# A change to a kernel

A Trainium2 kernel in raw Bass. Each change is traced through the code before it is run; then its result is given, and at the end why.

## The inputs

From the reference program:

~~~python
kernel_name = 'mk_adj_ffn_d2_adj_r2_ed9d74'
~~~

The reference program's inputs, by name, type and shape:

~~~text
x: float32 [16, 512, 128]
adj: float32 [16, 512, 512]
L0_gnn_W: float32 [128, 128]
L0_gnn_b: float32 [128]
L0_ffn_weight: float32 [128, 128]
L0_ffn_bias: float32 [128]
L1_gnn_w_se: float32 [3, 128]
L1_gnn_b_se: float32 [3]
L1_gnn_conv1_w: float32 [128, 128, 1]
L1_gnn_bn1_g: float32 [128]
L1_gnn_bn1_b: float32 [128]
L1_gnn_bn1_m: float32 [128]
L1_gnn_bn1_v: float32 [128]
L1_gnn_conv2_w: float32 [128, 128, 17]
L1_gnn_bn2_g: float32 [128]
L1_gnn_bn2_b: float32 [128]
L1_gnn_bn2_m: float32 [128]
L1_gnn_bn2_v: float32 [128]
L1_gnn_w_msg: float32 [128, 128]
L1_gnn_b_msg: float32 [128]
L1_gnn_w_ih: float32 [384, 256]
L1_gnn_b_ih: float32 [384]
L1_gnn_w_hh: float32 [384, 128]
L1_gnn_b_hh: float32 [384]
L1_ffn_ln_w: float32 [128]
L1_ffn_ln_b: float32 [128]
L1_ffn_W: float32 [128, 128]
L1_ffn_b: float32 [128]
~~~

## The kernel

This version passes the check below. Parts that the changes do not touch are left out, as marked.

~~~python
from contextlib import ExitStack
import concourse.bass as bass
from concourse import mybir
F32 = mybir.dt.float32
BF16 = mybir.dt.bfloat16
F32R = mybir.dt.float32r
ALU = mybir.AluOpType
ACT = mybir.ActivationFunctionType
AX_X = mybir.AxisListType.X
P = 128
B, N, C = 16, 512, 128
NT = N // P
TAPS = 17
HALO = TAPS // 2
EPS = 1e-5
ITERS = 30
STEP = 0.01
GT = 8
GROUPS = B * NT // GT
GN = GT * P
NSE = 3
QUAD = 32
KD = 3 * QUAD + 3 * NSE
HALF = P // 2
LAG_S = 2
LAG_V = 3
LAG_P = 4
LAG_A = 5
LAG_T = 6
ACT_TILES = (1, 1, 1, 1, 1, 1, 1, 1)
DVE_TILES = (2, 2, 2, 2, 2, 2, 2, 2)
EARLY = 6
def wait(eng, sem, count):
    if not isinstance(count, int) or count > 0:
        eng.wait_ge(sem, count)
def settle(eng, passed):
    eng.sem_inc(passed, 1)
def tiles(ap):
    return ap.rearrange("p (t c) -> p t c", c=C)
def spread(col, n, width):
    return col.rearrange("p (t o) -> p t o", o=1).broadcast_to([P, n, width])
def build(nc, x, adj, w0, b0, wf, bf, w_se, b_se, conv1_w, bn1, conv2_w, bn2, w_msg, b_msg,
          w_ih, b_ih, w_hh, b_hh, ln_w, ln_b, w1, b1, out):
    with ExitStack() as ctx:
        def sb(name, shape, dt=F32):
            return ctx.enter_context(nc.sbuf_tensor(name, shape, dt))
        def sem(name):
            return ctx.enter_context(nc.semaphore(name))
# ... lines 49 to 59 left out
        def sba(name, shape, dt=F32):
            return phase_a.enter_context(nc.sbuf_tensor(name, shape, dt))
        def split(name, shape):
            return sba(name + "_h", shape, F32R), sba(name + "_l", shape, F32R)
        work = sba("work", [P, 20 * N])
        def piece(first, count):
            return work[:, first * N:(first + count) * N]
        adj_in = [piece(4 * p, 4).rearrange("p (t m) -> p t m", m=N) for p in range(2)]
        adj_t = [piece(8 + 4 * p, 4).rearrange("p (t n) -> p t n", n=N) for p in range(2)]
# ... lines 69 to 73 left out
        NSPLIT = TAPS + 10
        wt = split("wt", [P, NSPLIT, C])
        W0, WF, MSG = range(3)
        w_full = sba("w_full", [P, 3, C])
        wse = split("wse", [P, 4, QUAD])
        gates = sba("gates", [P, 4 * N])
        gate_r, gate_z, gh_n, n_pre = (gates[:, N * j:N * j + N] for j in range(4))
# ... lines 81 to 88 left out
        bmsg_row = sba("bmsg_row", [P, C])
        emb_vec = sba("emb_vec", [KD, 8])
        ln_stat = sba("ln_stat", [P, 4, NT, 3])
        ln_ve = sba("ln_ve", [P, 4, NT])
# ... lines 93 to 103 left out
        h_pad = split("h_pad", [P, N + 2 * HALO])
        emb_m = sba("emb_m", [KD, N], F32R)
        emb_n = sba("emb_n", [KD, N], F32R)
        emb_f = [[sba(f"emb_f{w}{k}", [KD, N]) for k in range(2)] for w in range(2)]
        msg_pre = sba("msg_pre", [P, NT, C])
        msg_tok = sba("msg_tok", [P, NT, C])
        conv_pre = sba("conv_pre", [P, N])
        x_conv = split("x_conv", [P, N])
# ... lines 112 to 121 left out
        psum = ctx.enter_context(nc.psum_tensor("psum", [P, 8, N], F32))
        bank = [psum[:, i, :] for i in range(8)]
        TURN_A, TURN_B, TURN_X, TOK, CONV, CHAN, DIST_A, DIST_B = range(8)
# ... lines 125 to 169 left out
        s_emb_v = sem("s_emb_v")
        s_emb_hi = sem("s_emb_hi")
        s_emb_lo = sem("s_emb_lo")
        s_msg = sem("s_msg")
        s_msg_pre = sem("s_msg_pre")
        s_msg_tok = sem("s_msg_tok")
        s_conv2 = sem("s_conv2")
        s_conv_pre = sem("s_conv_pre")
# ... lines 178 to 182 left out
        s_edge_v = sem("s_edge_v")
        s_nmp = sem("s_nmp")
        s_x_nmp = sem("s_x_nmp")
        s_x_nmp_lo = sem("s_x_nmp_lo")
# ... lines 187 to 215 left out
        s_passed_sp = sem("s_passed_sp")
        s_passed_pool = sem("s_passed_pool")
        s_passed_dve = sem("s_passed_dve")
        block = ctx.enter_context(nc.Block())
        def graph(b):
            return bass.ds(b * NT, NT)
# ... lines 222 to 224 left out
        def col(v):
            return v.rearrange("(p o) -> p o", o=1)
# ... lines 227 to 230 left out
        EMB_BIAS = [(1, 0, 1.0), (1, 2, 1.0), (3, 2, 1.0), (5, 0, 2.0), (5, 1, 1.0), (7, 1, 1.0)]
        EMB_CONST = [(0, 0, 1.0), (0, 2, 1.0), (1, 1, -1.0), (2, 2, 1.0), (3, 0, 1.0), (3, 1, 1.0),
                     (4, 0, 2.0), (4, 1, 1.0), (5, 2, -1.0), (6, 1, 1.0), (7, 0, 1.0), (7, 2, 1.0)]
        NSMALL = len(small) + 4
# ... lines 235 to 240 left out
        NWEIGHTS = len(weights)
        FILLS = 8
        def embedding():
            at = 3 * C
            return bank[CONV + (FILLS - 2) % 4][:, at:at + NSE].rearrange("p (q t i) -> p q t i", q=1, t=1) \
                .broadcast_to([P, 4, 3, NSE])
        def parts_se(k):
            return wse[k][:, :, 0:3 * NSE].rearrange("p q (t i) -> p q t i", i=NSE)
        def steps(eng, step):
            step(None, 0, None, 0)
            step(None, 1, 0, 1)
            for b in range(2):
                step(b, b % 2, b + 1, b + 2)
            with eng.Fori(1, B // 2 - 1) as i:
                for p in range(2):
                    step(i * 2 + p, p, i * 2 + (p + 1), i * 2 + (p + 2))
            step(B - 2, 0, B - 1, None)
            step(B - 1, 1, None, None)
            step(B, 0, None, None)
        def slots(eng, slot):
            for k in range(EARLY, GROUPS):
                slot(0, k)
            with eng.Fori(1, ITERS) as it:
                for k in range(GROUPS):
                    slot(it, k)
            for k in range(GROUPS):
                slot(ITERS, k)
        def loaded(c, q):
            return (c + 2 - q) * 16
        def later(b):
            return b is not None and not (isinstance(b, int) and b == 0)
        def exists(b):
            return b is not None and not (isinstance(b, int) and b == B)
        def dve_norms(it, j):
            return it * sum(n > 0 for n in DVE_TILES) + sum(n > 0 for n in DVE_TILES[:j])
        def ends(b, last):
            return isinstance(b, int) and b == last
        def earlier(it, k, lag):
            if k >= lag:
                if isinstance(it, int) and it == ITERS:
                    return None
                return it, k - lag, it * GROUPS + (k - lag)
            if isinstance(it, int) and it == 0:
                return None
            return it - 1, k - lag + GROUPS, (it - 1) * GROUPS + (k - lag + GROUPS)
        @block.sync
        def _(sp):
            def load(b, p):
                wait(sp, s_adj_turned, 4 * (b - 1))
                settle(sp, s_passed_sp)
                wait(sp, s_deg, 3 * (b - 1))
                settle(sp, s_passed_sp)
                sp.dma_start(adj_in[p], adj_dram[b]).then_inc(s_in[p], 16)
                sp.dma_start(x_tok[:, graph(b), :], x_dram[b]).then_inc(s_in[p], 16)
# ... lines 295 to 309 left out
            for k in range(GROUPS):
                sp.wait_ge(f_out, k + 1)
                sp.dma_start(out_dram[:, GT * k:GT * k + GT, :], y_all[:, GT * k:GT * k + GT, :]).then_inc(s_store, 16)
            sp.wait_ge(s_store, 16 * GROUPS)
        @block.gpsimd
        def _(pool):
            pool.wait_ge(s_const, 1)
            pool.affine_select(out=ident[:], in_=ident[:], compare_op=ALU.is_equal, fill=0.0, base=0,
                               pattern=[[-1, P]], channel_multiplier=1).then_inc(s_ident, 1)
            def vectors():
                def pair(c):
                    return bcol[:, c:c + 2]
                count = [0]
                def link(ins):
                    count[0] += 1
                    ins.then_inc(s_chain, 1)
                    pool.wait_ge(s_chain, count[0])
                pool.wait_ge(s_small, 16 * NSMALL)
                link(pool.tensor_scalar(pair(T0), pair(V1), 1.0, EPS, ALU.mult, ALU.add))
                link(pool.tensor_tensor(pair(S0), pair(T0), half_neg[:, 0:2], ALU.pow))
                link(pool.tensor_tensor(pair(SC1), pair(S0), pair(G1), ALU.mult))
                link(pool.tensor_tensor(pair(U0), pair(M1), pair(SC1), ALU.mult))
                pool.tensor_tensor(pair(SH1), pair(BE1), pair(U0), ALU.subtract)
                link(pool.tensor_tensor(pair(S0), pair(BR), pair(HR), ALU.add))
                pool.tensor_scalar(pair(RZB), pair(S0), 0.5, None, ALU.mult)
                pool.tensor_scalar(bcol[:, HNB:HNB + 1], bcol[:, HN:HN + 1], 0.5, None, ALU.mult).then_inc(s_vectors, 1)
            def rstd(w, n):
                pool.wait_ge(s_stat[w], n + 1)
                settle(pool, s_passed_pool)
                pool.tensor_scalar(ln_ve[:, w, :], ln_stat[:, w, :, 2], 1.0 / C, EPS, ALU.mult, ALU.add).then_inc(s_rs[w], 1)
                pool.wait_ge(s_rs[w], 2 * n + 1)
                pool.tensor_tensor(ln_rs[:, w, :], ln_ve[:, w, :], half_neg[:, 0:NT], ALU.pow).then_inc(s_rs[w], 1)
            def edges(b, p, mt):
                pool.wait_ge(s_exp, 4 * b + mt + 1)
                pool.tensor_tensor(edge[:, mt, :], edge[:, mt, :], adj_t[p][:, mt, :], ALU.mult).then_inc(s_edge_p, 1)
            def slot(it, k):
                before = earlier(it, k, LAG_P)
                if before is None:
                    return
                _, j, s = before
                pool.wait_ge(f_v, s + 1)
                wait(pool, f_norm_act, s - 3)
                pool.tensor_tensor(f_rs[:, j % 4, :], f_var[:, j % 2, :], half_neg[:, 0:GT], ALU.pow).then_inc(f_pow, 1)
                pool.wait_ge(f_pow, s + 1)
                wait(pool, f_turn, s - 3)
                t = GT - ACT_TILES[j] - DVE_TILES[j]
                pool.tensor_tensor(tiles(h_ring[j % 4])[:, 0:t, :], tiles(g_ring[j])[:, 0:t, :],
                                   spread(f_rs[:, j % 4, 0:t], t, C), ALU.mult).then_inc(f_norm, 1)
            def step(b, p, c, d):
                l1 = exists(b)
                if l1:
                    for w in range(2):
                        pool.wait_ge(s_emb_sg, 2 * b + w + 1)
                        pool.tensor_tensor(emb_f[w][0][:], emb_f[w][0][:], emb_f[w][1][:], ALU.mult).then_inc(s_emb_v, 1)
                    pool.wait_ge(s_msg_pre, b + 1)
                    wait(pool, s_nmp, b)
                    settle(pool, s_passed_pool)
                    pool.tensor_scalar(msg_tok[:], msg_pre[:], 0.0, None, ALU.max).then_inc(s_msg_tok, 1)
                if b is None:
                    rstd(0, d)
                if c is not None:
                    rstd(1, c)
                if b is None and c is not None:
                    vectors()
                if l1:
                    edges(b, p, 0)
                if ends(b, B):
                    slot(0, 4)
                if later(b):
                    rstd(3, b - 1)
                if ends(b, B):
                    slot(0, 5)
                if l1:
                    edges(b, p, 2)
                if c is not None:
                    rstd(2, c)
                if l1:
                    pool.wait_ge(s_x_conv, 2 * b + 2)
                    wait(pool, s_z_ps, b)
                    pool.tensor_tensor(x_conv[1][:], conv_pre[:], x_conv[0][:].bitcast(F32), ALU.subtract).then_inc(s_x_conv_lo, 1)
                if d is not None:
                    if b is not None:
                        rstd(0, d)
                    pool.wait_ge(s_deg, 3 * d + 3)
                    wait(pool, s_x1, d)
                    pool.tensor_tensor(deg0[:, 2, :], deg0[:, 1, :], half_neg[:, 0:NT], ALU.pow).then_inc(s_dinv, 1)
                    pool.wait_ge(s_dinv, 2 * d + 1)
                    pool.tensor_tensor(dinv[:], deg0[:, 2, :], deg0[:, 0, :], ALU.mult).then_inc(s_dinv, 1)
            steps(pool, step)
            slots(pool, slot)
        @block.tensor
        def _(pe):
            pe.wait_ge(s_ident, 1)
            pe.wait_ge(s_folded0, 1)
            for j in range(2):
                m = pe.transpose(bank[CONV][:, C * j:C * j + C], nat[:, N_W0 + j, :], ident[:])
            m.then_inc(s_wturn0, 1)
            def spread_vectors():
                pe.wait_ge(s_folded1, 1)
                pe.matmul(bank[TURN_A][:, 0:C], b1_cols, ident[:], start=True, stop=True)
                for j in range(8):
                    m = pe.matmul(bank[TURN_A][0:KD, 2 * (C + j):2 * (C + j) + 1],
                                  emb_row[:, j, :, :].rearrange("o q i -> o (q i)")[:, 0:KD],
                                  ident[0:1, 0:1], start=True, stop=True)
                m.then_inc(s_rows, 1)
            def turn_weights(first, last):
                for f in range(first, last):
                    wait(pe, s_wlow, f - 3)
                    for i in range(4 if f < FILLS - 1 else 2):
                        k = 4 * f + i
                        rows = P
                        if f == FILLS - 1:
                            src = nat[:, (N_W1, N_MSG)[i], :]
                        elif k < TAPS:
                            src = conv2_nat[:, :, k]
                        elif k < NSPLIT:
                            src = nat[:, k - TAPS + N_IH, :]
                        else:
                            src, rows = nat[0:NSE, N_SE, :], NSE
                        m = pe.transpose(bank[CONV + f % 4][:, C * i:C * i + rows], src, ident[0:rows, 0:rows])
                    m.then_inc(s_wturn, 1)
            def w(j):
                return wt[0][:, j, :], wt[1][:, j, :]
            def product(dst, lhs, rhs, start=True, stop=True):
                pe.matmul(dst, lhs[0], rhs[0], start=start, stop=False)
                pe.matmul(dst, lhs[0], rhs[1], start=False, stop=False)
                return pe.matmul(dst, lhs[1], rhs[0], start=False, stop=stop)
            def cut(parts, first, count):
                return parts[0][:, first:first + count], parts[1][:, first:first + count]
            def turn(k, n):
                pe.wait_ge(s_norm[k], n + 1)
                for t in range(NT):
                    m = pe.transpose(bank[TURN_X][:, P * t:P * t + P], xh[:, t, :], ident[:])
                m.then_inc(s_turn[k], 1)
            def tokens(dst, lhs, weight, done):
                for t in range(NT):
                    m = pe.matmul(dst[:, C * t:C * t + C], lhs[:, P * t:P * t + P], w_full[:, weight, :], start=True, stop=True)
                m.then_inc(done, 1)
            def aggregate(q, first, last):
                for mt in range(first, last):
                    m = pe.matmul(bank[TURN_B], xs[:, mt, :], adj_t[q][:, mt, :], start=(mt == 0), stop=(mt == NT - 1))
                return m
            def adj_turn(d, p, mt):
                if mt >= 2:
                    pe.wait_ge(s_adjt_even if mt == 2 else s_adjt_odd, 2 * d + 1)
                bk = bank[TURN_A if mt % 2 == 0 else TURN_B]
                for t in range(NT):
                    m = pe.transpose(bk[:, P * t:P * t + P], adj_in[p][:, t, P * mt:P * mt + P], ident[:])
                m.then_inc(s_adj_turned, 1)
            def step(b, p, c, d):
                q = 1 - p
                l1 = exists(b)
                l0 = c is not None
                def conv2(first, last):
                    if not l1:
                        return
                    if first == 0:
                        pe.wait_ge(s_h1_lo, b + 1)
                        wait(pe, s_conv_pre, b)
                    for k in range(first, last):
                        m = product(bank[CONV], w(CONV2 + k), cut(h_pad, k, N), start=(k == 0), stop=(k == TAPS - 1))
                    if last == TAPS:
                        m.then_inc(s_conv2, 1)
                def dist(mt):
                    if not l1:
                        return
                    if mt == 0:
                        pe.wait_ge(s_emb_lo, b + 1)
                        wait(pe, s_r, b)
                    if mt == 1:
                        wait(pe, s_z, b)
                    if mt >= 2:
                        pe.wait_ge(s_exp, 4 * b + mt - 1)
                    pe.matmul(bank[DIST_A + mt % 2], emb_m[:, P * mt:P * mt + P], emb_n[:],
                              start=True, stop=True).then_inc(s_dist, 1)
                if l1:
                    if isinstance(b, int) and b == 0:
                        pe.wait_ge(s_ready, 1)
                    pe.wait_ge(s_xt[2], b + 1)
                    pe.wait_ge(s_xl, b + 1)
                    wait(pe, s_x_nmp_lo, b)
                    product(bank[CHAN], w(CONV1), cut(xc_s, 0, N)).then_inc(s_conv1, 1)
                    pe.wait_ge(s_xc, b + 1)
                    pe.wait_ge(s_x2, b + 1)
                    tokens(bank[TOK], xc[p], MSG, s_msg)
                if l0:
                    pe.wait_ge(s_xs, c + 1)
                    pe.wait_ge(s_adjt_even, 2 * c + 2)
                    pe.wait_ge(s_adjt_odd, 2 * c + 2)
                    if b is not None:
                        wait(pe, s_gh_n, b)
                    aggregate(q, 0, 2)
                if l1:
                    pe.wait_ge(s_h1, b + 1)
                    product(bank[CHAN][0:KD, :], [x[:].rearrange("p q i -> p (q i)")[:, 0:KD] for x in wse],
                            cut(xc_s, 0, N)).then_inc(s_emb, 1)
                if l0:
                    aggregate(q, 2, NT).then_inc(s_q, 1)
                conv2(0, 4)
                if l0:
                    if b is None:
                        pe.wait_ge(s_wfull, 1)
                    pe.wait_ge(s_xt[0], c + 1)
                    if l1:
                        pe.wait_ge(s_msg_pre, b + 1)
                    tokens(bank[TOK], xh_t, W0, s_agg)
                    if b is None:
                        spread_vectors()
                        turn_weights(0, 4)
                conv2(4, 8)
                if later(b):
                    pe.wait_ge(s_upd, b)
                    if not l1:
                        pe.wait_ge(s_x3, b - 1)
                    for t in range(NT):
                        m = pe.transpose(bank[TURN_X][:, C * t:C * t + C], upd[:, P * t:P * t + P], ident[:])
                    m.then_inc(s_back, 1)
                dist(0)
                dist(1)
                conv2(8, 15)
                if l0:
                    if later(b):
# ... lines 532 to 551 left out
                if l1:
                    pe.wait_ge(s_msg_tok, b + 1)
                    for mt in range(NT):
                        if mt % 2 == 0:
                            pe.wait_ge(s_edge_p, 2 * b + mt // 2 + 1)
                        else:
                            pe.wait_ge(s_edge_v, 2 * b + mt // 2 + 1)
                        m = pe.matmul(bank[CHAN], msg_tok[:, mt, :], edge[:, mt, :], start=(mt == 0), stop=(mt == NT - 1))
                    m.then_inc(s_nmp, 1)
                if d is not None:
                    adj_turn(d, p, 2)
# ... lines 563 to 593 left out
            def slot(it, k):
                if not (isinstance(it, int) and it == 0):
                    s = (it - 1) * GROUPS + k
                    pe.wait_ge(f_state, s + 1)
                    if isinstance(it, int) and it == ITERS:
                        if k >= 2:
                            pe.wait_ge(f_out, k - 1)
                        else:
                            pe.wait_ge(f_u, ITERS * GROUPS - 1 + k)
                    else:
                        pe.wait_ge(f_u, s + GROUPS - 1)
                    for h in range(2):
                        rows = slice(HALF * h, HALF * h + HALF)
                        pe.matmul(y_ps[k % 2][:, h, :], ones_bf[rows, :], bias1[rows, :, :].rearrange("p t c -> p (t c)"),
                                  start=True, stop=False, skip_group_check=True)
                    for h in range(2):
                        for t in range(NT):
                            m = pe.matmul(y_ps[k % 2][:, h, C * t:C * t + C], y_all[:, GT * k + NT * h + t, :], w1_t[:],
                                          start=False, stop=True, skip_group_check=True)
                    m.then_inc(f_mm, 1)
                before = earlier(it, k, LAG_T)
                if before is not None:
                    i, j, s = before
                    pe.wait_ge(f_norm, s + 1)
                    pe.wait_ge(f_norm_act, s + 1)
                    if DVE_TILES[j]:
                        pe.wait_ge(f_norm_dve, dve_norms(i, j) + 1)
                    wait(pe, f_state, s - 1)
                    for t in range(GT):
                        m = pe.transpose(g_ps[j % 2][:, t // NT, P * (t % NT):P * (t % NT) + P],
                                         tiles(h_ring[j % 4])[:, t, :], ident[:])
                    m.then_inc(f_turn, 1)
            slots(pe, slot)
        @block.scalar
        def _(act):
            act.wait_ge(s_wturn0, 1)
            act.activation(w_full[:, W0:W0 + 2, :], tiles(bank[CONV])[:, 0:2, :], ACT.Copy).then_inc(s_wfull, 1)
            def vec(c):
                return bcol[:, c:c + 1]
            def weights_high(first, last):
                for f in range(first, last):
                    act.wait_ge(s_wturn, f + 1)
                    n = min(4, NSPLIT - 4 * f)
                    ins = act.activation(wt[0][:, 4 * f:4 * f + n, :], tiles(bank[CONV + f % 4])[:, 0:n, :], ACT.Copy)
                    if f == FILLS - 2:
                        ins = act.activation(parts_se(0), embedding(), ACT.Copy)
                    ins.then_inc(s_whigh, 1)
                if last < FILLS - 1:
                    return
                act.wait_ge(s_wturn, FILLS)
                act.activation(w1_t[:], bank[CONV + (FILLS - 1) % 4][:, 0:C], ACT.Copy)
                act.activation(w_full[:, MSG, :], bank[CONV + (FILLS - 1) % 4][:, C:2 * C], ACT.Copy).then_inc(s_whigh, 1)
                act.wait_ge(s_vectors, 1)
            def adjt_even(c, q, mt):
                act.wait_ge(s_adj_turned, 4 * c + mt + 1)
                wait(act, s_edge_p, 2 * (c - 1))
                wait(act, s_edge_v, 2 * (c - 1))
                act.activation(adj_t[q][:, mt, :], bank[TURN_A], ACT.Copy).then_inc(s_adjt_even, 1)
            def exp(b, mt):
                act.wait_ge(s_dist, 4 * b + mt + 1)
                wait(act, s_nmp, b)
                act.activation(edge[:, mt, :], bank[DIST_A + mt % 2], ACT.Exp).then_inc(s_exp, 1)
            def slot(it, k):
                before = earlier(it, k, LAG_S)
                if before is not None:
                    _, j, s = before
                    act.wait_ge(f_u, s + 1)
                    act.activation(g_ring[j], u_ring[j % 2], ACT.Silu).then_inc(f_silu, 1)
                if not (isinstance(it, int) and it == ITERS):
                    if isinstance(it, int) and it == 0:
                        act.wait_ge(s_norm[3], GT // NT * (k + 1))
                        src = y_all[:, GT * k:GT * k + GT, :].rearrange("p t c -> p (t c)")
                    else:
                        act.wait_ge(f_mm, (it - 1) * GROUPS + k + 1)
                        src = y_ps[k % 2].rearrange("p h n -> p (h n)")
                    wait(act, f_u, it * GROUPS + k - 1)
                    act.activation(t_ring[k % 2], src, ACT.Tanh).then_inc(f_tanh, 1)
                before = earlier(it, k, LAG_A)
                if before is not None:
                    _, j, s = before
                    act.wait_ge(f_pow, s + 1)
                    wait(act, f_turn, s - 3)
                    for t in range(GT - ACT_TILES[j], GT):
                        ins = act.activation(tiles(h_ring[j % 4])[:, t, :], tiles(g_ring[j])[:, t, :], ACT.Copy,
                                             scale=f_rs[:, j % 4, t:t + 1])
                    ins.then_inc(f_norm_act, 1)
                before = earlier(it, k, LAG_T)
                if before is not None:
                    _, j, s = before
                    act.wait_ge(f_turn, s + 1)
                    act.activation(y_all[:, GT * j:GT * j + GT, :].rearrange("p t c -> p (t c)"),
                                   g_ps[j % 2].rearrange("p h n -> p (h n)"), ACT.Copy).then_inc(f_state, 1)
            def step(b, p, c, d):
                q = 1 - p
                l1 = exists(b)
                l0 = c is not None
                if l1:
                    act.wait_ge(s_conv1, b + 1)
                    wait(act, s_conv2, b)
                    act.activation(h_full[:], bank[CHAN], ACT.Relu, bias=vec(SH1), scale=vec(SC1))
                    act.activation(h_pad[0][:, HALO:HALO + N], bank[CHAN], ACT.Relu, bias=vec(SH1), scale=vec(SC1)).then_inc(s_h1, 1)
                    act.wait_ge(s_emb, b + 1)
                    wait(act, s_emb_lo, b)
                    for m in range(2):
                        for k in range(2):
                            j = 4 * m + 2 * k
                            ins = act.activation(emb_f[m][k][:], bank[CHAN][0:KD, :], ACT.Identity,
                                                 bias=emb_vec[:, j + 1:j + 2], scale=emb_vec[:, j:j + 1])
                        ins.then_inc(s_emb_sg, 1)
                if later(b):
                    act.wait_ge(s_n_pre, b)
                    wait(act, s_upd, b - 1)
                    act.activation(n_act[:], n_pre, ACT.Tanh, bias=vec(BN_)).then_inc(s_n, 1)
                if l0:
                    act.wait_ge(s_q, c + 1)
                    wait(act, s_ffn, c)
                    act.activation(xh_t[:], bank[TURN_B], ACT.Copy).then_inc(s_xt[0], 1)
                if ends(b, B):
                    slot(0, 4)
                    slot(0, 5)
                if l1:
                    wait(act, s_dist, 4 * b)
                    for m, emb in enumerate((emb_m, emb_n)):
                        act.wait_ge(s_emb_v, 2 * b + m + 1)
                        act.activation(emb[:], emb_f[m][0][:], ACT.Copy).then_inc(s_emb_hi, 1)
                    exp(b, 0)
                    exp(b, 1)
                if l0:
                    if b is None:
                        weights_high(0, 4)
                    act.wait_ge(s_turn[1], c + 1)
                    act.wait_ge(s_agg, c + 1)
                    act.activation(xh_t[:], bank[TURN_X], ACT.Copy, bias=1.0).then_inc(s_xt[1], 1)
                    if b is None:
                        weights_high(4, FILLS - 1)
                if l1:
                    exp(b, 2)
                    exp(b, 3)
                if ends(b, B - 1):
                    slot(0, 0)
                    slot(0, 1)
                if d is not None:
                    adjt_even(d, p, 0)
                if l1:
                    act.wait_ge(s_conv_pre, b + 1)
                    wait(act, s_z_ps, b)
                    act.activation(x_conv[0][:], conv_pre[:], ACT.Relu, bias=vec(SH2)).then_inc(s_x_conv, 1)
                    act.wait_ge(s_x_conv, 2 * b + 1)
                    act.activation(conv_pre[:], conv_pre[:], ACT.Relu, bias=vec(SH2)).then_inc(s_x_conv, 1)
                if ends(b, B - 1):
                    slot(0, 2)
                if l1:
                    act.wait_ge(s_nmp, b + 1)
                    act.activation(x_nmp[0][:], bank[CHAN], ACT.Copy).then_inc(s_x_nmp, 1)
                if d is not None:
                    adjt_even(d, p, 2)
                if l1:
                    act.wait_ge(s_ghn_ps, b + 1)
                    wait(act, s_rh, b)
                    act.activation(gh_n, bank[TURN_B], ACT.Identity, bias=vec(HNB), scale=0.5).then_inc(s_gh_n, 1)
                if ends(b, B - 1):
                    slot(0, 3)
                if l0:
                    act.wait_ge(s_turn[2], c + 1)
                    if later(b):
                        act.wait_ge(s_x_less_n, b)
                    act.activation(xc[q][:], bank[TURN_X], ACT.Copy).then_inc(s_xc, 1)
                    act.activation(xc_s[0][:], bank[TURN_X], ACT.Copy).then_inc(s_xt[2], 1)
                if l1:
                    act.wait_ge(s_r_ps, b + 1)
                    act.activation(gate_r, bank[DIST_A], ACT.Tanh, bias=vec(RZB), scale=0.5).then_inc(s_r, 1)
                if l1:
                    act.wait_ge(s_z_ps, b + 1)
                    wait(act, s_z_part, b)
                    act.activation(gate_z, bank[DIST_B], ACT.Tanh, bias=vec(ZZB), scale=0.5).then_inc(s_z, 1)
            steps(act, step)
            slots(act, slot)
        @block.vector
        def _(dve):
            count = [0]
            def link(ins):
                count[0] += 1
                ins.then_inc(s_fold, 1)
                dve.wait_ge(s_fold, count[0])
            def vec(c):
                return bcol[:, c:c + 1]
# ... lines 780 to 787 left out
            for j, t, value in EMB_CONST:
                ins = dve.memset(emb_row[:, j, :, NSE * t:NSE * t + NSE], value)
            link(ins)
            dve.wait_ge(s_first, 16 * 4)
            first = nat[:, N_W0:N_W0 + 2, :]
            link(dve.tensor_reduce(bcol[:, T0:T0 + 2], first, AX_X, ALU.add))
            link(dve.tensor_tensor(bcol[:, U0:U0 + 2], bcol[:, B0:B0 + 2], bcol[:, T0:T0 + 2], ALU.subtract))
            link(dve.tensor_scalar(bcol[:, T0:T0 + 2], bcol[:, U0:U0 + 2], 1.0 / C, None, ALU.mult))
            dve.tensor_tensor(first, first, spread(bcol[:, T0:T0 + 2], 2, C), ALU.add).then_inc(s_folded0, 1)
            def fold():
                w1_nat = nat[:, N_W1, :]
# ... lines 799 to 809 left out
                for j, t, scale in EMB_BIAS:
                    ins = dve.tensor_scalar(emb_row[:, j, :, NSE * t:NSE * t + NSE],
                                            emb_bias.rearrange("o (q i) -> o q i", q=1).broadcast_to([1, 4, NSE]),
                                            scale, None, ALU.mult)
                ins.then_inc(s_folded1, 1)
            def weights_low(first, last):
                for f in range(first, last):
                    dve.wait_ge(s_whigh, f + 1)
                    n = min(4, NSPLIT - 4 * f)
                    ins = dve.tensor_tensor(wt[1][:, 4 * f:4 * f + n, :], tiles(bank[CONV + f % 4])[:, 0:n, :],
                                            wt[0][:, 4 * f:4 * f + n, :].bitcast(F32), ALU.subtract)
                    if f == FILLS - 2:
                        ins = dve.tensor_tensor(parts_se(1), embedding(), parts_se(0).bitcast(F32), ALU.subtract)
                    ins.then_inc(s_wlow, 1)
            def take_rows():
                dve.wait_ge(s_rows, 1)
                dve.tensor_copy(emb_vec[:], bank[TURN_A][0:KD, 2 * C:2 * C + 16].rearrange("p (j o) -> p j o", o=2)[:, :, 0])
                dve.tensor_copy(part_f[:, 0, :], bank[TURN_A][:, 0:C]).then_inc(s_rows_read, 1)
            def split_bias():
# ... lines 829 to 833 left out
                link(dve.tensor_copy(part_bf[:, 0, :], part_f[:, 0, :]))
                link(dve.tensor_tensor(part_f[:, 1, :], part_f[:, 0, :], part_bf[:, 0, :], ALU.subtract))
                link(dve.tensor_copy(part_bf[:, 1, :], part_f[:, 1, :]))
                link(dve.tensor_tensor(part_f[:, 2, :], part_f[:, 1, :], part_bf[:, 1, :], ALU.subtract))
                dve.tensor_tensor(row_of[:], ident[:, 0:3], ident[:, HALF:HALF + 3], ALU.add)
                link(dve.tensor_copy(part_bf[:, 2, :], part_f[:, 2, :]))
# ... lines 840 to 845 left out
            def x_graph(b):
                return x_tok[:, graph(b), :]
            def stats(w, n):
                settle(dve, s_passed_dve)
                for t in range(0, NT, 2):
                    ins = dve.bn_stats(ln_stat[:, w, t:t + 2, :].rearrange("p t v -> p (t v)"),
                                       x_tok[:, bass.ds(n * NT + t, 2), :].rearrange("p t c -> p c t"))
                ins.then_inc(s_stat[w], 1)
            def degree(d, p):
                dve.wait_ge(s_in[p], loaded(d, p))
                wait(dve, s_dinv, 2 * d)
                dve.tensor_reduce(deg[:], adj_in[p], AX_X, ALU.add).then_inc(s_deg, 1)
                dve.wait_ge(s_deg, 3 * d + 1)
                dve.tensor_scalar(deg0[:, 0, :], deg[:], 0.0, None, ALU.not_equal).then_inc(s_deg, 1)
                dve.scalar_tensor_tensor(out=deg0[:, 1, :], in0=deg[:], scalar=0.0, in1=deg[:],
                                         op0=ALU.is_equal, op1=ALU.add).then_inc(s_deg, 1)
            def norm(w, n):
# ... lines 863 to 869 left out
                for t in range(NT):
                    dst = xh[:, t:t + 1, :] if w < 3 else y_all[:, bass.ds(n * NT + t, 1), :]
                    ins = dve.tensor_scalar(dst, x_tok[:, bass.ds(n * NT + t, 1), :], ln_stat[:, w, t, 1:2],
                                            ln_rs[:, w, t:t + 1], ALU.subtract, ALU.mult)
                ins.then_inc(s_norm[w], 1)
            def adjt_odd(c, q, mt):
                dve.wait_ge(s_adj_turned, 4 * c + mt + 1)
                wait(dve, s_edge_p, 2 * (c - 1))
                dve.tensor_copy(adj_t[q][:, mt, :], bank[TURN_B]).then_inc(s_adjt_odd, 1)
            def edges(b, p, mt):
                dve.wait_ge(s_exp, 4 * b + mt + 1)
                dve.tensor_tensor(edge[:, mt, :], edge[:, mt, :], adj_t[p][:, mt, :], ALU.mult).then_inc(s_edge_v, 1)
            def slot(it, k):
                before = earlier(it, k, LAG_A)
                if before is not None:
                    _, j, s = before
                    dve.wait_ge(f_pow, s + 1)
                    wait(dve, f_turn, s - 3)
                    first = GT - ACT_TILES[j] - DVE_TILES[j]
                    for t in range(first, first + DVE_TILES[j]):
                        ins = dve.tensor_scalar(tiles(h_ring[j % 4])[:, t, :], tiles(g_ring[j])[:, t, :],
                                                f_rs[:, j % 4, t:t + 1], None, ALU.mult)
                    ins.then_inc(f_norm_dve, 1)
                before = earlier(it, k, LAG_S)
                if before is not None:
                    _, j, s = before
                    dve.wait_ge(f_silu, s + 1)
                    wait(dve, f_v, s - 1)
                    for q in range(GT // 2):
                        both = g_ring[j][:, 2 * C * q:2 * C * q + 2 * C].rearrange("p (o c) -> p c o", o=2)
                        ins = dve.bn_stats(f_stat[:, j % 2, q, :], both)
                    ins.then_inc(f_bn, 1)
                group = slice(GT * k, GT * k + GT)
                if isinstance(it, int) and it == ITERS:
                    dve.wait_ge(f_mm, (ITERS - 1) * GROUPS + k + 1)
                    dve.tensor_tensor(y_all[:, group, :], x_tok[:, group, :],
                                      y_ps[k % 2].rearrange("p h (t c) -> p (h t) c", c=C), ALU.add).then_inc(f_out, 1)
                else:
                    s = it * GROUPS + k
                    dve.wait_ge(f_tanh, s + 1)
                    wait(dve, f_silu, s - 1)
                    if isinstance(it, int) and it == 0:
                        src = y_all[:, group, :].rearrange("p t c -> p (t c)")
                    else:
                        src = y_ps[k % 2].rearrange("p h n -> p (h n)")
                    dve.scalar_tensor_tensor(out=u_ring[k % 2], in0=t_ring[k % 2], scalar=STEP, in1=src,
                                             op0=ALU.mult, op1=ALU.add).then_inc(f_u, 1)
                before = earlier(it, k, LAG_V)
                if before is not None:
                    _, j, s = before
                    dve.wait_ge(f_bn, s + 1)
                    wait(dve, f_pow, s - 1)
                    squares = f_stat[:, j % 2, :, :].rearrange("p q (o w) -> p (q o) w", w=3)[:, :, 2]
                    dve.tensor_scalar(f_var[:, j % 2, :], squares, C * EPS, None, ALU.add).then_inc(f_v, 1)
            def step(b, p, c, d):
                q = 1 - p
                l1 = exists(b)
                l0 = c is not None
                if l0:
                    dve.wait_ge(s_norm[0], c + 1)
                    dve.wait_ge(s_dinv, 2 * c + 2)
                    wait(dve, s_q, c)
                    dve.scalar_tensor_tensor(out=xs[:], in0=xh[:], scalar=1.0, in1=spread(dinv[:], NT, C),
                                             op0=ALU.add, op1=ALU.mult).then_inc(s_xs, 1)
                    if b is None:
                        fold()
                        degree(d, p)
                        stats(0, d)
                if d is not None and (b is not None or not l0):
                    degree(d, p)
                    if b is None:
                        stats(0, d)
                if l1:
                    dve.wait_ge(s_h1, b + 1)
                    wait(dve, s_conv2, b)
                    dve.tensor_tensor(h_pad[1][:, HALO:HALO + N], h_full[:], h_pad[0][:, HALO:HALO + N].bitcast(F32),
                                      ALU.subtract).then_inc(s_h1_lo, 1)
                if l1:
                    dve.wait_ge(s_msg, b + 1)
                    wait(dve, s_msg_tok, b)
                    dve.tensor_tensor(msg_pre[:], tiles(bank[TOK]),
                                      bmsg_row[:].rearrange("p (o c) -> p o c", o=1).broadcast_to([P, NT, C]),
                                      ALU.add).then_inc(s_msg_pre, 1)
                if later(b):
                    dve.wait_ge(s_r, b)
                    dve.wait_ge(s_gh_n, b)
                    wait(dve, s_n, b - 1)
                    dve.scalar_tensor_tensor(out=n_pre, in0=gate_r, scalar=1.0, in1=gh_n,
                                             op0=ALU.add, op1=ALU.mult).then_inc(s_rh, 1)
                    dve.wait_ge(s_rh, b)
                    dve.wait_ge(s_gin_ps, b)
                    dve.tensor_tensor(n_pre, n_pre, bank[TURN_A], ALU.add).then_inc(s_n_pre, 1)
                    dve.wait_ge(s_n, b)
                    dve.tensor_tensor(x_less_n[:], xc[q][:], n_act[:], ALU.subtract).then_inc(s_x_less_n, 1)
                    dve.wait_ge(s_x_less_n, b)
                    dve.wait_ge(s_z, b)
                    dve.scalar_tensor_tensor(out=x_less_n[:], in0=gate_z, scalar=1.0, in1=x_less_n[:],
                                             op0=ALU.add, op1=ALU.mult).then_inc(s_z_part, 1)
                    dve.wait_ge(s_z_part, b)
                    wait(dve, s_back, b - 1)
                    dve.scalar_tensor_tensor(out=upd[:], in0=x_less_n[:], scalar=0.5, in1=n_act[:],
                                             op0=ALU.mult, op1=ALU.add).then_inc(s_upd, 1)
                if ends(b, B):
                    slot(0, 4)
                if l1:
                    dve.wait_ge(s_emb_hi, 2 * b + 2)
                    for m, emb, first, last in ((0, emb_m, 2, 4), (1, emb_n, 1, 2), (1, emb_n, 3, 4)):
                        rows = slice(QUAD * first, min(QUAD * last, KD))
                        ins = dve.tensor_tensor(emb[rows, :], emb_f[m][0][rows, :], emb[rows, :].bitcast(F32), ALU.subtract)
                    ins.then_inc(s_emb_lo, 1)
                if l0:
                    dve.wait_ge(s_agg, c + 1)
                    dve.tensor_tensor(agg_tok[:], tiles(bank[TOK]), spread(dinv[:], NT, C), ALU.mult).then_inc(s_agg_scaled, 1)
                    dve.wait_ge(s_agg_scaled, c + 1)
                    dve.scalar_tensor_tensor(out=x_graph(c), in0=agg_tok[:], scalar=0.0, in1=x_graph(c),
                                             op0=ALU.max, op1=ALU.add).then_inc(s_x1, 1)
                    dve.wait_ge(s_x1, c + 1)
                    stats(1, c)
                if later(b):
                    dve.wait_ge(s_back, b)
                    dve.tensor_tensor(x_graph(b - 1), x_graph(b - 1), tiles(bank[TURN_X]), ALU.add).then_inc(s_x3, 1)
                if l0:
                    norm(1, c)
                    if b is None:
                        weights_low(0, 4)
                        take_rows()
                if l1:
                    edges(b, p, 1)
                if later(b):
                    dve.wait_ge(s_x3, b)
                    stats(3, b - 1)
                if ends(b, B):
                    slot(0, 5)
                if l1:
                    edges(b, p, 3)
                if later(b):
                    norm(3, b - 1)
                if ends(b, B - 1):
                    slot(0, 0)
                    slot(0, 1)
                if l0:
                    dve.wait_ge(s_ffn, c + 1)
                    dve.tensor_tensor(x_graph(c), x_graph(c), tiles(bank[TOK]), ALU.add).then_inc(s_x2, 1)
                    dve.wait_ge(s_x2, c + 1)
                    stats(2, c)
                if l1:
                    dve.wait_ge(s_conv2, b + 1)
                    wait(dve, s_x_conv_lo, b)
                    dve.scalar_tensor_tensor(out=conv_pre[:], in0=bank[CONV], scalar=vec(SC2), in1=xc[p][:],
                                             op0=ALU.mult, op1=ALU.add).then_inc(s_conv_pre, 1)
                if ends(b, B - 1):
                    slot(0, 2)
                if d is not None:
                    adjt_odd(d, p, 1)
                if l0 and b is None:
                    weights_low(4, 6)
                    norm(2, c)
                    weights_low(6, 7)
                if d is not None:
                    adjt_odd(d, p, 3)
                if l0 and b is not None:
                    norm(2, c)
                if d is not None and b is not None:
                    stats(0, d)
                if l1:
                    dve.wait_ge(s_x_nmp, b + 1)
                    wait(dve, s_z_ps, b)
                    dve.tensor_tensor(x_nmp[1][:], bank[CHAN], x_nmp[0][:].bitcast(F32), ALU.subtract).then_inc(s_x_nmp_lo, 1)
                if ends(b, B - 1):
                    slot(0, 3)
                if l0:
                    dve.wait_ge(s_xt[2], c + 1)
                    dve.tensor_tensor(xc_s[1][:], xc[q][:], xc_s[0][:].bitcast(F32), ALU.subtract).then_inc(s_xl, 1)
                if d is not None:
                    norm(0, d)
# ... lines 1045 to 1048 left out
_INS = ['x', 'adj', 'L0_gnn_W', 'L0_gnn_b', 'L0_ffn_weight', 'L0_ffn_bias', 'L1_gnn_w_se', 'L1_gnn_b_se',
# ... lines 1050 to 1053 left out
def kernel(**inputs):
# ... lines 1055 to 1060 left out
    for name in _INS:
        a = _np.ascontiguousarray(inputs[name])
        arrays[f"in_{name}_dram"] = a
        aps[name] = nc.dram_tensor(f"in_{name}_dram", a.shape, _mybir.dt.from_np(a.dtype), kind="ExternalInput").ap()
    out = nc.dram_tensor("out_0_dram", inputs['x'].shape, _mybir.dt.float32, kind="ExternalOutput").ap()
# ... lines 1066 to 1074 left out
~~~

## The check

Each version is built for the chip and then run in the instruction-level simulator with its race detector on. The run must end, and the outputs must be finite and agree with the reference within bounds. A version can fail by a data race, a semaphore race, a deadlock, NaN or inf, wrong values, a read of memory that it has not written, or a refusal by the build. The simulator fills memory that was never written with NaN and refuses most reads of bytes that still belong to an earlier tile. The race detector takes semaphore waits and drains, with what follows from them, as order. Queue order serves between TensorE's matmuls and transposes, except in the row-tile case below; on another engine it does not order a compute instruction's write after an earlier compute instruction's read, whatever the distance. It also counts as data races, when nothing orders them, two engines on one PSUM bank and 32-partition quadrant, reads included; two matmuls from different row tiles of one tiling mode into one bank and quadrant; and two Pool instructions in which different Q7 cores both read or both write the same 16 partitions, the cores being counted from each operand's start partition. A wait on an engine's compute instruction covers its earlier compute instructions. Most reads of SBUF or PSUM bytes last written under another tensor's name are refused, padding included.

## Change 1, to the kernel above

~~~diff
--- before.py
+++ after.py
@@ -361,10 +361,11 @@
                     for w in range(2):
                         pool.wait_ge(s_emb_sg, 2 * b + w + 1)
                         pool.tensor_tensor(emb_f[w][0][:], emb_f[w][0][:], emb_f[w][1][:], ALU.mult).then_inc(s_emb_v, 1)
-                    pool.wait_ge(s_msg_pre, b + 1)
-                    wait(pool, s_nmp, b)
-                    settle(pool, s_passed_pool)
-                    pool.tensor_scalar(msg_tok[:], msg_pre[:], 0.0, None, ALU.max).then_inc(s_msg_tok, 1)
+                    pool.wait_ge(s_emb_hi, 2 * b + 2)
+                    for m, emb, first, last in ((0, emb_m, 2, 4), (1, emb_n, 1, 2), (1, emb_n, 3, 4)):
+                        rows = slice(QUAD * first, min(QUAD * last, KD))
+                        ins = pool.tensor_tensor(emb[rows, :], emb_f[m][0][rows, :], emb[rows, :].bitcast(F32), ALU.subtract)
+                    ins.then_inc(s_emb_lo, 1)
                 if b is None:
                     rstd(0, d)
                 if c is not None:
@@ -716,6 +717,9 @@
                     for m, emb in enumerate((emb_m, emb_n)):
                         act.wait_ge(s_emb_v, 2 * b + m + 1)
                         act.activation(emb[:], emb_f[m][0][:], ACT.Copy).then_inc(s_emb_hi, 1)
+                    act.wait_ge(s_msg_pre, b + 1)
+                    wait(act, s_nmp, b)
+                    act.activation(msg_tok[:], msg_pre[:], ACT.Relu).then_inc(s_msg_tok, 1)
                     exp(b, 0)
                     exp(b, 1)
                 if l0:
@@ -971,12 +975,6 @@
                                              op0=ALU.mult, op1=ALU.add).then_inc(s_upd, 1)
                 if ends(b, B):
                     slot(0, 4)
-                if l1:
-                    dve.wait_ge(s_emb_hi, 2 * b + 2)
-                    for m, emb, first, last in ((0, emb_m, 2, 4), (1, emb_n, 1, 2), (1, emb_n, 3, 4)):
-                        rows = slice(QUAD * first, min(QUAD * last, KD))
-                        ins = dve.tensor_tensor(emb[rows, :], emb_f[m][0][rows, :], emb[rows, :].bitcast(F32), ALU.subtract)
-                    ins.then_inc(s_emb_lo, 1)
                 if l0:
                     dve.wait_ge(s_agg, c + 1)
                     dve.tensor_tensor(agg_tok[:], tiles(bank[TOK]), spread(dinv[:], NT, C), ALU.mult).then_inc(s_agg_scaled, 1)
~~~

### Trace

1. The hunks.
- Pool `step`: the `msg_tok` relu goes, with its waits on `s_msg_pre`, `s_nmp` and one `settle`. Three subtracts arrive, writing `emb_m`, `emb_n` (F32R, [KD, N]), reading `emb_f`, waiting on `s_emb_hi`, incrementing `s_emb_lo`.
- Act `step`: a Relu from `msg_pre` to `msg_tok` is added after the two `emb` copies, waiting on `s_msg_pre`, `s_nmp`, incrementing `s_msg_tok`.
- DVE `step`: the three subtracts go, with `wait_ge(s_emb_hi, 2 * b + 2)`.

2. Shapes. KD = 96 + 9 = 105. Call the subtracts A: `emb_m` rows 64:105 (41 partitions), B: `emb_n` rows 32:64, C: `emb_n` rows 96:105. All operands lie in SBUF, start on multiples of 32, and share one start partition within each instruction. Whether Pool may write an F32R output: the passing code has `pool.tensor_tensor(x_conv[1][:], ...)` into an F32R tensor, which shows the dtype builds on Pool; about a 41-partition operand starting at 64 on Pool, the Trainium skill does not say. First writers: act's Copy writes all of `emb[:]`, and act's Identity then Pool's mult write `emb_f[m][0]`.

3. Cross-engine order for the subtracts. At b = 0 Pool waits `s_emb_hi` >= 2, at b = 7 >= 16, at b = 15 >= 32; act increments twice per graph. Each Copy follows `act.wait_ge(s_emb_v, 2 * b + m + 1)`, so the Pool mults are complete before the subtracts begin. The next graph's overwrite of `emb_f` stands behind `wait(act, s_emb_lo, b)`, and of `emb` behind `wait(act, s_dist, 4 * b)`. PE's `dist(0)` waits `s_emb_lo` >= b + 1, raised by C, and a wait on a compute instruction covers the engine's earlier compute instructions. These edges hold.

4. Deadlock? At b = 0 Pool now blocks on `s_emb_hi` >= 2 before `rstd(1, c)`. Act reaches the copies after `s_emb`, `s_q` and `s_emb_v`; `s_emb_v` comes from the Pool mults just above, and `s_q` needs `s_xs`, whose `s_dinv` came in the previous step. For later b act also waits `s_n_pre`, which DVE raises after `msg_pre`, behind `wait(dve, s_msg_tok, b)`, raised by act in step b - 1. The new act wait `s_msg_pre` >= b + 1 needs PE's `s_msg`, issued early in PE's step. `s_nmp` >= b belongs to the previous step. The printed lines give no cycle; parts of PE `step` and `norm` are left out.

5. The relu on act. `msg_pre` is read after `s_msg_pre`; `msg_tok` is written after `wait(act, s_nmp, b)`, which covers PE's read for graph b - 1. DVE rewrites `msg_pre` only after `wait(dve, s_msg_tok, b)`. The count of `s_msg_tok` stays one per graph: 1 at b = 0, 16 at b = 15. Relu equals max with 0, and its neighbours, the `emb` Copy and `exp`, touch other buffers. Safe as written.

6. Waits that went. Pool loses `s_nmp` >= b, which also ordered its `edges(b, p, 0)` write after PE's read of `edge`. `pool.wait_ge(s_exp, 4 * b + mt + 1)` restores it, since `exp` holds `wait(act, s_nmp, b)`. DVE loses `s_emb_hi`; its later work on `agg_tok`, `x_tok` and `edge` carries waits on `s_agg`, `s_back` and `s_exp`. No printed line waits on `s_passed_pool`.

7. A, B, C as neighbours on Pool. No semaphore stands between them; only C carries `then_inc`. The Trainium skill, GPSIMD Engine Reference, states that consecutive Pool instructions are no barrier between Q7 cores. The check counts two Pool instructions as racing where different cores both read or both write the same 16 partitions, cores counted from each operand's start partition.
- A starts at 64: core 0 takes 64–79, core 1 80–95, core 2 96–104.
- B starts at 32: core 0 takes 32–47, core 1 48–63.
- C starts at 96: core 0 takes 96–104.

8. Overlaps. B shares no partition with A or C. A and C share partitions 96–104: core 2 in A, core 0 in C, both reading and both writing there. Does differing storage close it? A touches `emb_m` and `emb_f[0][0]`, C touches `emb_n` and `emb_f[1][0]`, so the bytes are disjoint. The rule is worded by partitions, not bytes, so the pair meets it. Is it unordered? The only wait, `s_emb_hi`, precedes both; B between them is no wait.

9. Further neighbours. After C, `rstd(1, c)` waits on `s_stat[1]`, then writes `ln_ve` from partition 0, so core 6 takes 96–111 and core 2 takes 32–47, against core 0 in C and B. `s_stat[1]` follows `s_agg`, which PE raises before `dist(0)` waits on `s_emb_lo`, so no printed wait orders these either. Printed Pool operands of the passing version all start at partition 0, where the cores always agree.

10. Weighing. No deadlock, unwritten read or value change was found. A build refusal of the 41-partition operand would come earlier but has no stated rule behind it. The A–C pair is unordered on every schedule and is met at b = 0, with the `rstd` pairing behind it. The main doubt is whether the detector demands shared bytes. The forecast is a data race between the Pool subtracts on partitions 96–104.

Verdict before the run: it fails with a data race (chance of passing: 22 in 100).

### Result

The version failed with a data race.

~~~text
RaceCondition: Serialization hazard (Pool instruction with Q7 core 2 reading SBUF partitions 96-111 then Pool instruction with Q7 core 0 reading SBUF partitions 96-111): the earlier instruction is Pool instruction #29 and engine Pool is only synchronized with Pool instructions through #28 when the current instruction issues; two Q7 cores both reading, or both writing, the same 16 SBUF partitions at the same time can corrupt data and hang the Pool engine (seen on trn2 hardware). Make the Pool engine wait for the earlier instruction's completion before it issues the current one.
Earlier instruction:
I-222 :  PL TensorTensor wait:S[s_emb_hi]>=2 out=[dt.float32r@emb_m_set+32768:[[512, 41], [1, 512]]] in=[dt.float32@emb_f00_set+32768:[[512, 41], [1, 512]], dt.float32@emb_m_set+32768:[[512, 41], [1, 512]]] op=AluOpType.subtract 
Current instruction:
I-224 :  PL TensorTensor out=[dt.float32r@emb_n_set+49152:[[512, 9], [1, 512]]] in=[dt.float32@emb_f10_set+49152:[[512, 9], [1, 512]], dt.float32@emb_n_set+49152:[[512, 9], [1, 512]]] op=AluOpType.subtract  update:S[s_emb_lo]++1
~~~

## Trying a fix

Steps 7 to 9 found it: instruction #29 (I-222) is A, whose core 2 serves 96-111; I-224 is C, core 0 there. Splitting A at partition 96 aligns the cores; a Pool wait on `s_emb_lo` closes step 9's pairings of B and C with `rstd` and `edges`.

~~~diff
--- before.py
+++ after.py
@@ -363,8 +363,9 @@
                         pool.tensor_tensor(emb_f[w][0][:], emb_f[w][0][:], emb_f[w][1][:], ALU.mult).then_inc(s_emb_v, 1)
                     pool.wait_ge(s_emb_hi, 2 * b + 2)
-                    for m, emb, first, last in ((0, emb_m, 2, 4), (1, emb_n, 1, 2), (1, emb_n, 3, 4)):
+                    for m, emb, first, last in ((0, emb_m, 2, 3), (0, emb_m, 3, 4), (1, emb_n, 1, 2), (1, emb_n, 3, 4)):
                         rows = slice(QUAD * first, min(QUAD * last, KD))
                         ins = pool.tensor_tensor(emb[rows, :], emb_f[m][0][rows, :], emb[rows, :].bitcast(F32), ALU.subtract)
                     ins.then_inc(s_emb_lo, 1)
+                    pool.wait_ge(s_emb_lo, b + 1)
                 if b is None:
                     rstd(0, d)
~~~

Rows 64:96, 96:105, 32:64 and 96:105 now give each shared 16-partition block to core 0. The following wait covers all four subtracts before Pool work starting at partition 0. `s_emb_lo` still rises once per graph, so its other waits keep their counts, and the new wait depends only on work already issued. The remaining risk is a second race hidden behind the first, perhaps from the removed `settle` or the moved relu. Chance of passing: 84 in 100.

The patched version passed the check.

The run confirms the split and the wait only together; neither was tested alone, and the patched version was not run on a chip. The patch cures the fault, keeps all that change 1 moved, and gives up overlap between the subtracts and later Pool work. The try credits step 9 with pairings with "`rstd` and `edges`"; step 9 names only `rstd`. The pairing with `edges` was not open: `edges(b, p, 0)` waits on `s_exp` >= 4b + 1, `exp(b, 0)` waits on `s_dist`, and `dist(0)` waits on `s_emb_lo` >= b + 1. That holds at b = 15 too, where `edges` follows the subtracts directly.

## Why change 1 failed

The deciding rule comes from the message: two Q7 cores both reading, or both writing, the same 16 partitions need a completion wait between them, whether or not they share bytes. In the passing kernel these subtracts ran on DVE, outside this rule.

The message reports that this can corrupt data and hang the Pool engine, as seen on trn2. Not run on a chip.

The trace in hindsight. Steps 7 and 8 decided it, and they hold. Step 4 rested partly on left-out lines of PE `step` and `norm`; step 9 claimed only that no printed wait orders `rstd`. The first result settles both doubts of step 10: the detector needs no shared bytes, since `emb_m` and `emb_n` are separate tensors, and the build accepts the 41-partition F32R operand starting at 64 on Pool. The `rstd` pairing of step 9 was not reported, as that run stopped earlier. The patched version closes it with a wait, so no run tested that pairing alone.

To carry over. When instructions with different start partitions are moved to Pool, count the Q7 cores from each operand's start partition and look for a 16-partition group that two cores both read or both write, even in different tensors. Such a pair needs a wait on the earlier instruction's completion or an explicit drain between the two, or, where they share no bytes, a split of the operands that gives the shared group to the same core in both. Check the Pool instructions that follow as well.
